# A change to a kernel

A Trainium2 kernel in raw Bass. Each change is traced through the code before it is run; then its result is given, and at the end why.

## The inputs

From the reference program:

~~~python
kernel_name = 'mk_macaron_d1_jaxref_r8_8e13c1'
~~~

The reference program's inputs, by name, type and shape:

~~~text
L0_attn_u: float32 [1, 1024, 256]
L0_attn_in_proj_w: float32 [1288, 256]
L0_attn_conv_w: float32 [768, 4]
L0_attn_conv_b: float32 [768]
L0_attn_dt_bias: float32 [8]
L0_attn_A_log: float32 [8]
L0_attn_D_skip: float32 [8]
L0_attn_norm_w: float32 [512]
L0_attn_out_proj_w: float32 [256, 512]
L0_ffn_gate_W_packed: int32 [2048, 128]
L0_ffn_gate_scales: float32 [2048, 8]
L0_ffn_up_W_packed: int32 [2048, 128]
L0_ffn_up_scales: float32 [2048, 8]
L0_ffn_down_W_packed: int32 [256, 1024]
L0_ffn_down_scales: float32 [256, 64]
~~~

## The kernel

This version passes the check below. Parts that the changes do not touch are left out, as marked.

~~~python
from contextlib import ExitStack
import numpy as np
import concourse.bass as bass
from concourse import mybir
P = 128
SEQ = 1024
D = 256
TILE = 256
TT = TILE // P
NT = SEQ // TILE
MLP = 2048
UNITS = MLP // P
CH = UNITS // 2
WCOL = 256
DI = 512
NH = 8
HD = DI // NH
CT = 6
TAPS = 4
NPROJ = 2 * DI + 2 * P + NH
EPS = 1e-5
F32 = mybir.dt.float32
F16 = mybir.dt.float16
I32 = mybir.dt.int32
U32 = mybir.dt.uint32
ALU = mybir.AluOpType
ACT = mybir.ActivationFunctionType
AX = mybir.AxisListType
ACTIVATION_BITS = 10
FFN_BITS = 12
PROJ_BITS = 14
HIDDEN_BITS = -8
SMALLEST = 2.0 ** -30
CODE_BITS = 14
LOG_TERMS = 6
DECAY_FLOOR = -60000.0
START_LEAD = 2
START_UNITS = ([(0, n) for n in range(START_LEAD)]
               + [u for n in range(START_LEAD, UNITS) for u in ((0, n), (1, n - START_LEAD))]
               + [(1, n) for n in range(UNITS - START_LEAD, UNITS)])
def unit_bank(q):
    return 1 if q == UNITS - 1 else q % 3
def start_bank(q):
    return q % 3
def before_in_bank(q, bank):
    earlier = [u for u in range(q) if bank(u) == bank(q)]
    return earlier[-1] if earlier else (-2, -1, -2)[bank(q)]
DOWN_LAG = 3
LARGEST_AT = 24
RING = 4
F, M = "f", "m"
class Order:
    def __init__(self, names):
        self.names = names.split()
        assert len(set(self.names)) == len(self.names)
    def after(self, name, tile):
        return tile * len(self.names) + self.names.index(name) + 1
    def all(self, tiles):
        return tiles * len(self.names)
PE_M = Order("dt xc0 xc1 xc2 z0 cum z1 seg0a seg0b bt cb seg1a seg1b xt0 off0 xt1 diag0 "
             "state0 off1 diag1 state1 yt0 out0 yt1 out1")
ACT_M = Order("xc0 spe xc1 xc2 th0 zt0 zh0 th1 zt1 zh1 th2 ex La0 Lb0 bt La1 Lb1 xt0 xt1 sq0 "
              "yh0 sq1 yh1")
CONV = [f"cv{p}_{k}" for p in range(3) for k in range(2 * TAPS)]
DVE_M = Order(" ".join(["v", "na"] + CONV[:8] + ["e2", "er", "r", "r2"]
# ... lines 66 to 69 left out
POOL_M = Order("Rh0 Rl0 Rh1 Rl1 M0 xD0 xe0 yx0 sd0 M1 xD1 xe1 yx1 sd1 ve0 rs0 yn0 ve1 rs1 yn1")
DVE_LN = Order("stats0 stats1 aggr0 aggr1 xn0 xn1 lo")
POOL_LN = Order("ve rstd")
PE_AT = {0: "dt xc0", 1: "xc1", 2: "xc2", 3: "z0 cum", 4: "z1", 5: "seg0a seg0b bt",
         6: "cb seg1a seg1b", 7: "xt0 off0", 8: "xt1 diag0", 9: "state0 off1", 10: "diag1 state1",
         12: "yt0", 13: "out0 LN_m", 14: "yt1 LN_f", 15: "out1"}
ACT_AT = {0: "xc0", 1: "spe xc1", 2: "xc2 th0", 3: "zt0 zh0 th1", 4: "zt1 zh1 th2",
          5: "ex La0 Lb0 bt", 6: "La1 Lb1", 7: "xt0", 8: "xt1", 10: "sq0", 12: "yh0 sq1",
          14: "LN_m yh1"}
DVE_AT = {0: "v na", 1: "cv0", 2: "soft xs0", 3: "cv1", 4: "cv2 halo xs1", 5: "xs2 zg0 zg1",
          6: "cb", 7: "xd0", 8: "off0 xd1", 9: "y0 g0 st0", 10: "off1 y1 g1 st1",
          11: "stats", 12: "scale", 13: "yl0 out0", 14: "LN_m yl1", 15: "out1"}
POOL_AT = {3: "Rh0 Rl0", 4: "Rh1 Rl1", 6: "M0", 7: "xD0 xe0", 8: "yx0 sd0 M1", 9: "xD1 xe1",
           10: "yx1 sd1", 11: "ve0 rs0 yn0 rstd", 12: "ve1 rs1 yn1"}
def steps(engine, step):
    with engine.Fori(1, NT + 1) as s:
        step(s, True, True)
    step(NT + 1, False, True)
    step(NT + 2, False, False)
def macaron(nc, x, packed, scales, w_in, conv_w, conv_b, dt_bias, A_log, D_skip, norm_w, w_out,
            consts, out):
    with ExitStack() as ctx:
        def sb(name, shape, dt=F32):
            return ctx.enter_context(nc.sbuf_tensor(name, shape, dt))
        def sem(name):
            return ctx.enter_context(nc.semaphore(name))
        gate_up = [ctx.enter_context(nc.psum_tensor(f"gate_up{b}", [P, 2, TILE], F32)) for b in range(3)]
        down = ctx.enter_context(nc.psum_tensor("down", [P, TT, D], F32))
        R = [ctx.enter_context(nc.psum_tensor(f"mixed{b}", [P, 512], F32)) for b in range(4)]
# ... lines 99 to 105 left out
        WORDS = 3 * WCOL
        early = sb("early", [P, 11 * WORDS])
        def part(at, n, dt=F32):
            return early[:, at:at + n].bitcast(dt) if dt != F32 else early[:, at:at + n]
        pk = part(0, 2 * WORDS, U32).rearrange("p (c n) -> p c n", c=2)
        sc = part(2 * WORDS, 2 * WORDS).rearrange("p (c n) -> p c n", c=2)
        t0, t1 = part(4 * WORDS, WORDS, U32), part(5 * WORDS, WORDS, U32)
        codes = part(6 * WORDS, WORDS, U32)
        wfull = part(7 * WORDS, 4 * WORDS).rearrange("p (c n) -> p c n", c=2)
        whi = sb("whi", [P, CH, 3, 2, WCOL], F16)
        wlo = sb("wlo", [P, CH, 3, 2, WCOL], F16)
# ... lines 117 to 137 left out
        def of_tile(buffer, t):
            at = (t % NT) * (TT * D)
            cols = buffer[:, at:at + TT * D] if isinstance(t, int) else buffer[:, bass.ds(at, TT * D)]
            return cols.rearrange("p (t d) -> p t d", t=TT)
# ... lines 142 to 153 left out
        HALO = TAPS - 1
# ... lines 155 to 159 left out
        MORE = 2 * CT * TILE
# ... lines 161 to 171 left out
        L = part(MORE, TT * NH * P).rearrange("p (q h l) -> p q h l", q=TT, h=NH)
# ... lines 173 to 186 left out
        yve = sb("yve", [P, TT])
        yrs = sb("yrs", [P, TT])
        yn = sb("yn", [P, TT, DI])
        yT_hi = sb("yT_hi", [P, 4, P], F16)
        yT_lo = sb("yT_lo", [P, 4, P], F16)
        s_sflat, s_cst, s_small, s_win, s_wout = map(sem, "sflat_in cst_in small_in win_in wout_in".split())
        s_chunk = [sem("chunk_in0"), sem("chunk_in1")]
        s_x = [sem("x0_in"), sem("x1_in"), sem("x_rest_in")]
        s_out = sem("out_stored")
        set_dve, set_pe, set_act, set_pool = map(sem, "setup_dve setup_pe setup_act setup_pool".split())
        s_decoded, s_full, s_whi, s_wlo, s_wlo_down = map(
            sem, "codes_ready wfull_ready whi_ready wlo_gate_up_ready wlo_down_ready".split())
        s_step = sem("decode_step")
        gu_done, gelu_done, hidden_done, hi_done, lo_done, down_done, pass_read = map(
            sem, "gate_up_done gelu_done hidden_done hidden_hi_done hidden_lo_done down_done pass_read".split())
        m_pe, m_act, m_dve, m_pool = map(sem, "mamba_pe mamba_act mamba_dve mamba_pool".split())
        ln_dve = {s: sem(f"ln_dve_{s}") for s in (F, M)}
        ln_pool = {s: sem(f"ln_pool_{s}") for s in (F, M)}
        ln_pe = {s: sem(f"ln_pe_{s}") for s in (F, M)}
        ln_act = {s: sem(f"ln_act_{s}") for s in (F, M)}
        m_ffn, m_in, m_out = (pw[:, n:n + 1] for n in range(3))
        r_ffn, r_in, r_out = (pw[:, 3 + n:4 + n] for n in range(3))
        f_code = pw[:, 6:7]
        c_gate = pw[:, 7:8]
        c_up = pw[:, 8:9]
        c_down = pw[:, 9:10]
# ... lines 213 to 217 left out
        m_cube = pw[:, 15:16]
        x_t = x.rearrange("o (n t p) d -> (o n) p t d", p=P, t=TT)
        out_t = out.rearrange("o (n t p) d -> (o n) p t d", p=P, t=TT)
        down_bank = [down, R[3][:, :].rearrange("p (t d) -> p t d", t=TT)]
        def unit_number(f, n):
            return START_UNITS.index((f, n)) if isinstance(f, int) and f < 2 else f * UNITS + n
        block = ctx.enter_context(nc.Block())
        @block.sync
        def _(sync):
            def chunk(c):
                if c >= 2:
                    sync.wait_ge(s_full, c - 1)
                sync.dma_start(pk[:, c % 2, :].bitcast(I32), packed[:, c]).then_inc(s_chunk[c % 2], 16)
                for b in range(8):
                    sync.dma_start(sc[16 * b:16 * b + 16, c % 2, :],
                                   scales[b, c].rearrange("m n -> (m n)").partition_broadcast(16)).then_inc(s_chunk[c % 2], 16)
            sync.dma_start(sflat[:], scales.rearrange("b c m n -> (b c m n)").rearrange("(p f) -> p f", p=P)).then_inc(s_sflat, 16)
            sync.dma_start(of_tile(ffn_in, 0), x_t[0]).then_inc(s_x[0], 16)
            sync.dma_start(cst[:], consts).then_inc(s_cst, 16)
            chunk(0)
            sync.dma_start(of_tile(ffn_in, 1), x_t[1]).then_inc(s_x[1], 16)
            chunk(1)
            for t in range(2, NT):
                sync.dma_start(of_tile(ffn_in, t), x_t[t]).then_inc(s_x[2], 16)
            sync.dma_start(cw[:], conv_w).then_inc(s_small, 16)
            sync.dma_start(cb[:], conv_b).then_inc(s_small, 16)
            sync.dma_start(nw[:], norm_w).then_inc(s_small, 16)
            for t in range(TT):
                sync.dma_start(dtb[:, t, :], dt_bias.partition_broadcast(P)).then_inc(s_small, 16)
                sync.dma_start(negA[:, t, :], A_log.partition_broadcast(P)).then_inc(s_small, 16)
            sync.dma_start(dsk[:], D_skip.partition_broadcast(P)).then_inc(s_small, 16)
            chunk(2)
            sync.dma_start(win, w_in).then_inc(s_win, 16)
            sync.dma_start(wout, w_out).then_inc(s_wout, 16)
            for c in range(3, CH):
                chunk(c)
            with sync.Fori(0, NT) as t:
                sync.wait_ge(pass_read, NT + 1 + t)
                sync.dma_start(out_t[bass.ds(t, 1)].rearrange("o p t d -> p (o t) d"), of_tile(ffn_out, t)).then_inc(s_out, 16)
            sync.wait_ge(s_out, 16 * NT)
        @block.tensor
        def _(pe):
            def layer_norm_transpose(s, index, bank, free, use=None):
                use = use or s
                pe.wait_ge(ln_dve[s], DVE_LN.after("xn1", index))
                for semaphore, value in free:
                    pe.wait_ge(semaphore, value)
                for t in range(TT):
                    for kk in range(2):
                        mm = nc.tensor.transpose(R[bank][:, kk * TILE + t * P:kk * TILE + (t + 1) * P],
                                                 xn[use][:, t, kk::2], ident)
                mm.then_inc(ln_pe[s], 1)
            def gate_up_unit(f, n, q, base, bank):
                start = base is None
                tokens = M if start and f == 1 else F
                if n == 0:
                    pe.wait_ge(ln_dve[F], DVE_LN.after("lo", f))
                before = before_in_bank(q, bank)
                if not start:
                    pe.wait_ge(hidden_done, base + before + 1)
                elif before >= 0:
                    pe.wait_ge(hidden_done, before + 1)
                if start and f == 0 and n % 2 == 0:
                    pe.wait_ge(s_wlo, n // 2 + 1)
                    pe.wait_ge(s_wlo_down, n // 2 + 1)
                c, e = n // 2, n % 2
                for mat in range(2):
                    o = gate_up[bank(q)][:, mat, :]
                    for kk in range(2):
                        hi = whi[:, c, mat, kk, e * P:(e + 1) * P]
                        lo = wlo[:, c, mat, kk, e * P:(e + 1) * P]
                        nc.tensor.matmul(o, hi, xT_hi[tokens][:, kk, :], start=(kk == 0), stop=False)
                        nc.tensor.matmul(o, hi, xT_lo[tokens][:, kk, :], start=False, stop=False)
                        mm = nc.tensor.matmul(o, lo, xT_hi[tokens][:, kk, :], start=False, stop=(kk == 1))
                mm.then_inc(gu_done, 1)
            def down_unit(f, n):
                pe.wait_ge(lo_done, unit_number(f, n) + 1)
                start = isinstance(f, int) and f < 2
                if n == 0 and not start:
                    pe.wait_ge(pass_read, f)
                c, e, place = n // 2, n % 2, unit_number(f, n) % RING if start else n % RING
                for t in range(TT):
# ... lines 300 to 308 left out
            def three(o, lhs, rhs, start, stop):
                nc.tensor.matmul(o, lhs[0], rhs[0], start=start, stop=False)
                nc.tensor.matmul(o, lhs[0], rhs[1], start=False, stop=False)
                return nc.tensor.matmul(o, lhs[1], rhs[0], start=False, stop=stop)
            def mamba(name, s):
                t = s - 1
                def act_did(event):
                    pe.wait_ge(m_act, ACT_M.after(event, t))
                def dve_did(event):
                    pe.wait_ge(m_dve, DVE_M.after(event, t))
                def pool_did(event):
                    pe.wait_ge(m_pool, POOL_M.after(event, t))
                q = int(name.rstrip("ab")[-1]) if name.rstrip("ab")[-1] in "0123456789" else 0
                tok = slice(q * P, (q + 1) * P)
                tokens = (xT_hi[M], xT_lo[M])
                if name == "dt":
                    pe.wait_ge(ln_dve[M], DVE_LN.after("lo", t))
                    cols = slice(DI + CT * P, NPROJ)
                    for b in range(TT):
# ... lines 328 to 331 left out
                elif name.startswith("xc"):
                    if q == 0:
                        pe.wait_ge(ln_dve[F], DVE_LN.after("lo", s + 1))
                    elif q == 2:
                        act_did("xc0")
# ... lines 337 to 343 left out
                elif name == "cum":
                    dve_did("dA")
                    pe.wait_ge(pass_read, s + 1)
                    for n, mat in enumerate((incl, ones, later)):
                        mm = nc.tensor.matmul(R[3][:, n * TT * NH:(n + 1) * TT * NH], mat, sp["dA"][:], start=True, stop=True)
# ... lines 349 to 379 left out
                elif name.startswith("off"):
                    if q == 0:
                        dve_did("cb")
                        pe.wait_ge(set_pool, 1)
                    else:
                        dve_did("st0")
# ... lines 386 to 418 left out
            def largest(g):
                w = 1 if g == 0 else 2
                pe.wait_ge(set_dve, SET_DVE_MAX[g])
                nc.tensor.transpose(R[1][0:w, 0:P], mx[:, g:g + w], ident).then_inc(set_pe, 1)
                pe.wait_ge(set_dve, SET_DVE_DIAG[g])
                nc.tensor.matmul(R[1][:, 256:256 + w], ones[0:w, :], mdiag[0:w, 0:w],
                                 start=True, stop=True).then_inc(set_pe, 1)
            pe.wait_ge(s_cst, 16)
            largest(0)
            layer_norm_transpose(F, 0, 0, [])
# ... lines 429 to 439 left out
            layer_norm_transpose(M, 0, 2, [(ln_dve[F], DVE_LN.after("lo", 1))])
            def step(s, with_mamba, next_ffn):
                f = s + 1
                for n in range(UNITS):
# ... lines 444 to 460 left out
        def _(act):
            def layer_norm_hi(s, index, bank, free, use=None):
                for semaphore, value in free:
                    act.wait_ge(semaphore, value)
                act.wait_ge(ln_pe[s], index + 1)
                nc.scalar.activation(xT_hi[use or s][:].rearrange("p k t -> p (k t)"), R[bank][:, :], ACT.Copy).then_inc(ln_act[s], 1)
            def mamba(name, t):
                def pe_did(event):
                    act.wait_ge(m_pe, PE_M.after(event, t))
                def dve_did(event, tile=t):
                    act.wait_ge(m_dve, DVE_M.after(event, tile))
# ... lines 472 to 512 left out
            def weight_hi(c):
                act.wait_ge(s_full, c + 1)
                nc.scalar.activation(whi[:, c, :, :, :].rearrange("p m k n -> p m n k"),
                                     wfull[:, c % 2, :].rearrange("p (m n k) -> p m n k", m=3, k=2), ACT.Copy).then_inc(s_whi, 1)
            def gelu_unit(number, bank):
                act.wait_ge(gu_done, number + 1)
                nc.scalar.activation(gelu[bank][:], gate_up[bank][:, 0, :], ACT.Gelu_apprx_tanh, scale=c_gate).then_inc(gelu_done, 1)
            def hi_unit(number, place, bank, first):
                act.wait_ge(hidden_done, number + 1)
                if not first:
                    act.wait_ge(down_done, number + 1 - RING)
                nc.scalar.activation(hid_hi[:, place, :], hidden[bank][:], ACT.Copy).then_inc(hi_done, 1)
            layer_norm_hi(F, 0, 0, [])
            weight_hi(0)
            for q, (f, n) in enumerate(START_UNITS):
                if (f, n) == (1, 0):
                    layer_norm_hi(F, 1, 2, [], use=M)
                for c in range(1, CH):
                    if q == max(0, 4 * c - 5):
                        weight_hi(c)
                gelu_unit(q, start_bank(q))
                if q >= 1:
                    hi_unit(q - 1, (q - 1) % RING, start_bank(q - 1), q - 1 < RING)
                if q == LARGEST_AT + 2:
                    act.wait_ge(set_dve, SET_DVE_POW[1])
                    act.wait_ge(s_small, 16 * (4 + 2 * TT))
                    nc.scalar.activation(negA[:], negA[:], ACT.Exp).then_inc(set_act, 1)
# ... lines 540 to 545 left out
            layer_norm_hi(M, 0, 2, [(gu_done, 2 * UNITS)])
            def step(s, with_mamba, next_ffn):
                f = s + 1
                for n in range(UNITS):
# ... lines 550 to 563 left out
        def _(dve):
            def wait_apart(semaphore, value):
                dve.wait_ge(semaphore, value)
                if not isinstance(value, int):
                    cell = next(spare_cells)
                    nc.vector.memset(spare_dve[:, cell:cell + 1], 0.0)
            def layer_norm_stats(s, index, use=None):
                use = use or s
                for t in range(TT):
                    nc.vector.bn_stats(stats[use][:, t, :], of_tile(ln_src[s], index)[:, t, :]).then_inc(ln_dve[s], 1)
            def layer_norm_aggregate(s, index, use=None):
                use = use or s
                wait_apart(ln_dve[s], DVE_LN.after("stats1", index))
                for t in range(TT):
                    nc.vector.bn_aggr(aggr[use][:, t, :], stats[use][:, t, :]).then_inc(ln_dve[s], 1)
            def layer_norm_scale(s, index, use=None):
                use = use or s
                dve.wait_ge(ln_pool[s], POOL_LN.after("rstd", index))
                for t in range(TT):
                    nc.vector.tensor_scalar(xn[use][:, t, :], of_tile(ln_src[s], index)[:, t, :], aggr[use][:, t, 0:1],
                                            rstd[use][:, t:t + 1], ALU.subtract, ALU.mult).then_inc(ln_dve[s], 1)
            def layer_norm_lo(s, index, bank, use=None):
                use = use or s
                dve.wait_ge(ln_act[s], index + 1)
                nc.vector.tensor_tensor(xT_lo[use][:].rearrange("p k t -> p (k t)"), R[bank][:, :],
                                        xT_hi[use][:].rearrange("p k t -> p (k t)"), ALU.subtract).then_inc(ln_dve[s], 1)
            def own(name, t):
                dve.wait_ge(m_dve, DVE_M.after(name, t))
# ... lines 592 to 632 left out
            def mamba(name, t):
                def pe_did(event):
                    dve.wait_ge(m_pe, PE_M.after(event, t))
                def act_did(event):
                    dve.wait_ge(m_act, ACT_M.after(event, t))
# ... lines 638 to 684 left out
                elif name.startswith("yl"):
                    act_did(f"yh{q}")
                    ins = nc.vector.tensor_tensor(yT_lo[:].rearrange("p c l -> p (c l)"), R[q][:, :],
                                                  yT_hi[:].rearrange("p c l -> p (c l)"), ALU.subtract)
                elif name.startswith("out"):
                    pe_did(f"out{q}")
                    ins = nc.vector.scalar_tensor_tensor(of_tile(ffn_in, t)[:, q, :], R[3][:, 0:D], c_out,
                                                         of_tile(ffn_out, t)[:, q, :], ALU.mult, ALU.add)
                ins.then_inc(m_dve, 1)
            def decode(c):
                dve.wait_ge(s_chunk[c % 2], 16 * 9 * (c // 2 + 1))
                nc.vector.tensor_scalar(t0, pk[:, c % 2, :], 0xFF, 12, ALU.bitwise_and, ALU.logical_shift_left).then_inc(s_step, 1)
                dve.wait_ge(s_step, 3 * c + 1)
                nc.vector.scalar_tensor_tensor(t1, pk[:, c % 2, :], 24, t0, ALU.logical_shift_left, ALU.bitwise_or).then_inc(s_step, 1)
                dve.wait_ge(s_step, 3 * c + 2)
                nc.vector.tensor_scalar(t0, t1, 3, 0x0E000E00, ALU.logical_shift_right, ALU.bitwise_and).then_inc(s_step, 1)
                dve.wait_ge(s_step, 3 * c + 3)
                nc.vector.scalar_tensor_tensor(codes, t1, 0x80008000, t0, ALU.bitwise_and, ALU.bitwise_or).then_inc(s_decoded, 1)
            def weight_full(c):
                dve.wait_ge(s_decoded, c + 1)
                if c >= 2:
                    dve.wait_ge(s_wlo, c - 1)
                    dve.wait_ge(s_wlo_down, c - 1)
                nc.vector.scalar_tensor_tensor(
                    wfull[:, c % 2, :].rearrange("p (n k) -> p n k", k=2),
                    codes.bitcast(F16).rearrange("p (n k) -> p n k", k=2), f_code,
                    sc[:, c % 2, :].rearrange("p (n o) -> p n o", o=1).to_broadcast([P, 3 * WCOL, 2]),
                    ALU.mult, ALU.mult).then_inc(s_full, 1)
            def weight_lo_down(c):
                dve.wait_ge(s_whi, c + 1)
                nc.vector.tensor_tensor(
                    wlo[:, c, 2, :, :].rearrange("p k n -> p n k"),
                    wfull[:, c % 2, :].rearrange("p (m n k) -> p m n k", m=3, k=2)[:, 2, :, :],
                    whi[:, c, 2, :, :].rearrange("p k n -> p n k"), ALU.subtract).then_inc(s_wlo_down, 1)
            def hidden_unit(number, bank, before):
                dve.wait_ge(gelu_done, number + 1)
                if before is not None:
                    dve.wait_ge(lo_done, before + 1)
                nc.vector.scalar_tensor_tensor(hidden[bank][:], gate_up[bank][:, 1, :], c_up, gelu[bank][:], ALU.mult, ALU.mult).then_inc(hidden_done, 1)
            def pass_end(f, units_done, bank=0):
                dve.wait_ge(down_done, units_done)
                flat = lambda ap: ap.rearrange("p t d -> p (t d)")
                nc.vector.scalar_tensor_tensor(flat(of_tile(ffn_out, f)), flat(down_bank[bank][:]), c_down,
                                               flat(of_tile(ffn_in, f)), ALU.mult, ALU.add).then_inc(pass_read, 1)
            done = [0]
            def chained(ins):
                done[0] += 1
                ins.then_inc(set_dve, 1)
                dve.wait_ge(set_dve, done[0])
            chained(nc.vector.memset(half[:], -0.5))
            chained(nc.vector.memset(xc[:, :, 0:HALO], 0.0))
            dve.wait_ge(s_sflat, 16)
            chained(nc.vector.tensor_reduce(mx[:, 0:1], sflat[:], AX.X, ALU.max, apply_absolute_value=True))
            assert done[0] == SET_DVE_MAX[0]
            dve.wait_ge(s_x[0], 16)
            layer_norm_stats(F, 0)
            layer_norm_aggregate(F, 0)
            def powers(g, w):
                dve.wait_ge(set_pe, 2 * g + 1)
                chained(nc.vector.tensor_reduce(mrow[0:w, 0:1], R[1][0:w, 0:P], AX.X, ALU.max))
                chained(nc.vector.tensor_scalar(mdiag[0:w, 0:w], ident[0:w, 0:w], mrow[0:w, 0:1], None, ALU.mult))
                assert done[0] == SET_DVE_DIAG[g]
                dve.wait_ge(set_pe, 2 * g + 2)
                chained(nc.vector.tensor_scalar(pw[:, g:g + w], R[1][:, 256:256 + w], SMALLEST, None, ALU.max))
                chained(nc.vector.tensor_scalar(pw[:, g:g + w].bitcast(U32), pw[:, g:g + w].bitcast(U32), 0x7F800000, None, ALU.bitwise_and))
                chained(nc.vector.reciprocal(pw[:, 3 + g:3 + g + w], pw[:, g:g + w]))
            dve.wait_ge(s_cst, 16)
            powers(0, 1)
            chained(nc.vector.tensor_scalar(f_code, r_ffn, 2.0 ** (CODE_BITS + FFN_BITS), None, ALU.mult))
            layer_norm_scale(F, 0)
            decode(0)
            weight_full(0)
            chained(nc.vector.tensor_scalar(c_gate, m_ffn, 2.0 ** -(FFN_BITS + ACTIVATION_BITS), None, ALU.mult))
            chained(nc.vector.tensor_scalar(c_up, r_ffn, 2.0 ** (HIDDEN_BITS - FFN_BITS - ACTIVATION_BITS), None, ALU.mult))
            chained(nc.vector.tensor_tensor(m_cube, m_ffn, m_ffn, ALU.mult))
            chained(nc.vector.tensor_tensor(m_cube, m_cube, m_ffn, ALU.mult))
            chained(nc.vector.tensor_scalar(c_down, m_cube, 0.5 * 2.0 ** -(FFN_BITS + HIDDEN_BITS), None, ALU.mult))
            assert done[0] == SET_DVE_POW[0], done
            layer_norm_lo(F, 0, 0)
            dve.wait_ge(s_x[1], 16)
            layer_norm_stats(F, 1, use=M)
            weight_lo_down(0)
            layer_norm_aggregate(F, 1, use=M)
            decode(1)
            weight_full(1)
            layer_norm_scale(F, 1, use=M)
            def setup_largest():
                dve.wait_ge(s_small, 16 * (4 + 2 * TT))
                dve.wait_ge(s_win, 16)
                dve.wait_ge(s_wout, 16)
                for k in range(4):
                    chained(nc.vector.tensor_scalar(wout[:, k, :], wout[:, k, :], nw[:, k:k + 1], None, ALU.mult))
                chained(nc.vector.tensor_scalar(cw[:], cw[:], 0.5, None, ALU.mult))
                chained(nc.vector.tensor_scalar(cb[:], cb[:], 0.5, None, ALU.mult))
                chained(nc.vector.tensor_copy(incl16[:], incl))
                chained(nc.vector.tensor_copy(later16[:], later))
                chained(nc.vector.tensor_reduce(mx[:, 1:2], win.rearrange("p k n -> p (k n)"), AX.X, ALU.max, apply_absolute_value=True))
                chained(nc.vector.tensor_reduce(mx[:, 2:3], wout.rearrange("p k n -> p (k n)"), AX.X, ALU.max, apply_absolute_value=True))
                chained(nc.vector.memset(pw[:, 13:15], 0.0))
                assert done[0] == SET_DVE_MAX[1], done
            def setup_powers():
                powers(1, 2)
                chained(nc.vector.tensor_scalar(pw[:, 13:15], pw[:, 4:6], 2.0 ** PROJ_BITS, None, ALU.mult))
                chained(nc.vector.tensor_scalar(c_in, m_in, 2.0 ** -(PROJ_BITS + ACTIVATION_BITS), None, ALU.mult))
                chained(nc.vector.tensor_scalar(c_in_half, m_in, 2.0 ** -(PROJ_BITS + ACTIVATION_BITS + 1), None, ALU.mult))
                chained(nc.vector.tensor_scalar(c_out, m_out, 2.0 ** -(PROJ_BITS + ACTIVATION_BITS), None, ALU.mult))
                assert done[0] == SET_DVE_POW[1], done
            def setup_lo():
                dve.wait_ge(set_act, 3)
                flat = lambda ap: ap.rearrange("p k n -> p (k n)")
                chained(nc.vector.scalar_tensor_tensor(flat(win_lo[:]), flat(win), f_in, flat(win_hi[:]), ALU.mult, ALU.subtract))
                chained(nc.vector.scalar_tensor_tensor(flat(wout_lo[:]), flat(wout), f_out, flat(wout_hi[:]), ALU.mult, ALU.subtract))
                assert done[0] == SET_DVE_END
            first_out = START_UNITS.index((0, UNITS - 1)) + DOWN_LAG
            for q, (f, n) in enumerate(START_UNITS):
                if (f, n) == (1, 0):
                    layer_norm_lo(F, 1, 2, use=M)
                for c in range(2, CH):
                    if q == max(0, 4 * c - 9):
                        decode(c)
                    if q == max(1, 4 * c - 8):
                        weight_full(c)
                for c in range(1, CH):
                    if q == max(0, 4 * c - 5):
                        weight_lo_down(c)
                before = before_in_bank(q, start_bank)
                hidden_unit(q, start_bank(q), before if before >= 0 else None)
                if q == LARGEST_AT:
                    setup_largest()
                    setup_powers()
                if q == LARGEST_AT + 4:
# ... lines 816 to 829 left out
            pass_end(1, 2 * UNITS, bank=1)
            def step(s, with_mamba, next_ffn):
                f = s + 1
                for n in range(UNITS):
# ... lines 834 to 863 left out
        def _(pool):
            def wait_apart(semaphore, value):
                pool.wait_ge(semaphore, value)
                if not isinstance(value, int):
                    cell = next(spare_cells)
                    nc.gpsimd.tensor_tensor(spare_pool[:, cell:cell + 1], half[:], half[:], ALU.add)
            def layer_norm_rstd(s, index, use=None):
                use = use or s
                wait_apart(ln_dve[s], DVE_LN.after("aggr1", index))
                g = 2.0 ** (-2 * ACTIVATION_BITS)
                nc.gpsimd.tensor_scalar(ve[use][:], aggr[use][:, :, 1], EPS, g, ALU.add, ALU.mult).then_inc(ln_pool[s], 1)
                pool.wait_ge(ln_pool[s], POOL_LN.after("ve", index))
                nc.gpsimd.tensor_tensor(rstd[use][:], ve[use][:], half[:].to_broadcast([P, TT]), ALU.pow).then_inc(ln_pool[s], 1)
            def mamba(name, t):
                def pe_did(event):
                    pool.wait_ge(m_pe, PE_M.after(event, t))
                def act_did(event):
                    pool.wait_ge(m_act, ACT_M.after(event, t))
                def dve_did(event):
                    pool.wait_ge(m_dve, DVE_M.after(event, t))
                q = int(name[-1])
                by_head = lambda ap: ap.rearrange("p (h d) -> p h d", h=NH)
# ... lines 886 to 902 left out
                elif name[:2] == "yx":
                    dve_did(f"off{q}")
                    pool.wait_ge(m_pool, POOL_M.after(f"xD{q}", t))
                    ins = nc.gpsimd.tensor_tensor(yo[:, q, :], yo[:, q, :], xD[:, q, :], ALU.add)
                elif name[:2] == "sd":
# ... lines 908 to 912 left out
                elif name[:2] == "rs":
                    pool.wait_ge(m_pool, POOL_M.after(f"ve{q}", t))
                    ins = nc.gpsimd.tensor_tensor(yrs[:, q:q + 1], yve[:, q:q + 1], half[:], ALU.pow)
                elif name[:2] == "yn":
                    wait_apart(m_pool, POOL_M.after(f"rs{q}", t))
                    ins = nc.gpsimd.tensor_scalar(yn[:, q, :], y[:, q, :], yrs[:, q:q + 1], 2.0 ** ACTIVATION_BITS, ALU.mult, ALU.mult)
                ins.then_inc(m_pool, 1)
            def lo_unit(number, place, bank):
                pool.wait_ge(hi_done, number + 1)
                nc.gpsimd.tensor_tensor(hid_lo[:, place, :], hidden[bank][:], hid_hi[:, place, :],
                                        ALU.subtract).then_inc(lo_done, 1)
            def weight_lo(c):
                pool.wait_ge(s_whi, c + 1)
                for mat in range(2):
                    ins = nc.gpsimd.tensor_tensor(
                        wlo[:, c, mat, :, :].rearrange("p k n -> p n k"),
                        wfull[:, c % 2, :].rearrange("p (m n k) -> p m n k", m=3, k=2)[:, mat, :, :],
                        whi[:, c, mat, :, :].rearrange("p k n -> p n k"), ALU.subtract)
                ins.then_inc(s_wlo, 1)
            nc.gpsimd.memset(state[:], 0.0).then_inc(set_pool, 1)
            pool.wait_ge(set_dve, 1)
            layer_norm_rstd(F, 0)
            weight_lo(0)
            layer_norm_rstd(F, 1, use=M)
            for q in range(2 * UNITS):
                for c in range(1, CH):
                    if q == max(0, 4 * c - 5):
                        weight_lo(c)
                if q >= 1:
                    lo_unit(q - 1, (q - 1) % RING, start_bank(q - 1))
                if q == LARGEST_AT + 4:
                    layer_norm_rstd(F, 2)
            layer_norm_rstd(M, 0)
            last = 2 * UNITS - 1
            lo_unit(last, last % RING, start_bank(last))
            def step(s, with_mamba, next_ffn):
                f = s + 1
                for n in range(UNITS):
# ... lines 951 to 962 left out
SET_DVE_MAX = (3, 25)
SET_DVE_DIAG = (5, 27)
SET_DVE_POW = (14, 34)
SET_DVE_END = 36
def kernel(L0_attn_u, L0_attn_in_proj_w, L0_attn_conv_w, L0_attn_conv_b, L0_attn_dt_bias, L0_attn_A_log,
# ... lines 968 to 971 left out
    def rows(a, last):
        return np.asarray(a).reshape(CH, P, 2, last).transpose(3, 0, 2, 1).reshape(last, CH, 2 * P)
    def cols(a, per):
        return np.asarray(a).reshape(D, CH, per).transpose(2, 1, 0)
    packed = np.stack([rows(L0_ffn_gate_W_packed, P), rows(L0_ffn_up_W_packed, P),
                       cols(L0_ffn_down_W_packed, P)], axis=2)
    scales = np.stack([rows(L0_ffn_gate_scales, 8), rows(L0_ffn_up_scales, 8),
                       cols(L0_ffn_down_scales, 8)], axis=2)
# ... lines 980 to 998 left out
    args = [nc.dram_tensor(k, v.shape, mybir.dt.from_np(v.dtype), kind="ExternalInput").ap() for k, v in arrays.items()]
    out = nc.dram_tensor("out", (1, SEQ, D), F32, kind="ExternalOutput").ap()
# ... lines 1001 to 1004 left out
~~~

## The check

Each version is built for the chip and then run in the instruction-level simulator with its race detector on. The run must end, and the outputs must be finite and agree with the reference within bounds. A version can fail by a data race, a semaphore race, a deadlock, NaN or inf, wrong values, a read of memory that it has not written, or a refusal by the build. The simulator fills memory that was never written with NaN and refuses most reads of bytes that still belong to an earlier tile.

## Change 1, to the kernel above

~~~diff
--- before.py
+++ after.py
@@ -34,10 +34,16 @@
 CODE_BITS = 14
 LOG_TERMS = 6
 DECAY_FLOOR = -60000.0
-START_LEAD = 2
-START_UNITS = ([(0, n) for n in range(START_LEAD)]
-               + [u for n in range(START_LEAD, UNITS) for u in ((0, n), (1, n - START_LEAD))]
-               + [(1, n) for n in range(UNITS - START_LEAD, UNITS)])
+START_UNITS = ([(f, n) for c in range(CH - 2) for f in range(2) for n in (2 * c, 2 * c + 1)]
+               + [(0, UNITS - 4), (0, UNITS - 3), (1, UNITS - 4), (0, UNITS - 2), (0, UNITS - 1),
+                  (1, UNITS - 3), (1, UNITS - 2), (1, UNITS - 1)])
+def first_unit(c):
+    return START_UNITS.index((0, 2 * c))
+def pool_matrices(c):
+    return min(c, 2)
+def lo_parts_done(c):
+    by_pool = sum(pool_matrices(b) for b in range(c + 1))
+    return by_pool, 3 * (c + 1) - by_pool
 def unit_bank(q):
     return 1 if q == UNITS - 1 else q % 3
 def start_bank(q):
@@ -190,12 +196,13 @@
         yT_hi = sb("yT_hi", [P, 4, P], F16)
         yT_lo = sb("yT_lo", [P, 4, P], F16)
         s_sflat, s_cst, s_small, s_win, s_wout = map(sem, "sflat_in cst_in small_in win_in wout_in".split())
-        s_chunk = [sem("chunk_in0"), sem("chunk_in1")]
+        s_words = [sem("words_in0"), sem("words_in1")]
+        s_scales = [sem("scales_in0"), sem("scales_in1")]
         s_x = [sem("x0_in"), sem("x1_in"), sem("x_rest_in")]
         s_out = sem("out_stored")
         set_dve, set_pe, set_act, set_pool = map(sem, "setup_dve setup_pe setup_act setup_pool".split())
-        s_decoded, s_full, s_whi, s_wlo, s_wlo_down = map(
-            sem, "codes_ready wfull_ready whi_ready wlo_gate_up_ready wlo_down_ready".split())
+        s_decoded, s_full, s_whi, s_wlo_pool, s_wlo_dve = map(
+            sem, "codes_ready wfull_ready whi_ready wlo_by_pool wlo_by_dve".split())
         s_step = sem("decode_step")
         gu_done, gelu_done, hidden_done, hi_done, lo_done, down_done, pass_read = map(
             sem, "gate_up_done gelu_done hidden_done hidden_hi_done hidden_lo_done down_done pass_read".split())
@@ -224,19 +231,27 @@
         block = ctx.enter_context(nc.Block())
         @block.sync
         def _(sync):
-            def chunk(c):
+            def words(c):
+                if c >= 2:
+                    sync.wait_ge(s_decoded, c - 1)
+                sync.dma_start(pk[:, c % 2, :].bitcast(I32), packed[:, c]).then_inc(s_words[c % 2], 16)
+            def chunk_scales(c):
                 if c >= 2:
                     sync.wait_ge(s_full, c - 1)
-                sync.dma_start(pk[:, c % 2, :].bitcast(I32), packed[:, c]).then_inc(s_chunk[c % 2], 16)
-                for b in range(8):
-                    sync.dma_start(sc[16 * b:16 * b + 16, c % 2, :],
-                                   scales[b, c].rearrange("m n -> (m n)").partition_broadcast(16)).then_inc(s_chunk[c % 2], 16)
+                sync.dma_start(sc[:, c % 2, :],
+                               scales[:, c].rearrange("b m (o n) -> b o (m n)", o=1).to_broadcast([8, 16, 3 * WCOL])
+                               ).then_inc(s_scales[c % 2], 16)
             sync.dma_start(sflat[:], scales.rearrange("b c m n -> (b c m n)").rearrange("(p f) -> p f", p=P)).then_inc(s_sflat, 16)
             sync.dma_start(of_tile(ffn_in, 0), x_t[0]).then_inc(s_x[0], 16)
+            words(0)
             sync.dma_start(cst[:], consts).then_inc(s_cst, 16)
-            chunk(0)
+            chunk_scales(0)
+            words(1)
+            chunk_scales(1)
             sync.dma_start(of_tile(ffn_in, 1), x_t[1]).then_inc(s_x[1], 16)
-            chunk(1)
+            words(2)
+            chunk_scales(2)
+            words(3)
             for t in range(2, NT):
                 sync.dma_start(of_tile(ffn_in, t), x_t[t]).then_inc(s_x[2], 16)
             sync.dma_start(cw[:], conv_w).then_inc(s_small, 16)
@@ -246,11 +261,12 @@
                 sync.dma_start(dtb[:, t, :], dt_bias.partition_broadcast(P)).then_inc(s_small, 16)
                 sync.dma_start(negA[:, t, :], A_log.partition_broadcast(P)).then_inc(s_small, 16)
             sync.dma_start(dsk[:], D_skip.partition_broadcast(P)).then_inc(s_small, 16)
-            chunk(2)
+            chunk_scales(3)
             sync.dma_start(win, w_in).then_inc(s_win, 16)
             sync.dma_start(wout, w_out).then_inc(s_wout, 16)
-            for c in range(3, CH):
-                chunk(c)
+            for c in range(4, CH):
+                words(c)
+                chunk_scales(c)
             with sync.Fori(0, NT) as t:
                 sync.wait_ge(pass_read, NT + 1 + t)
                 sync.dma_start(out_t[bass.ds(t, 1)].rearrange("o p t d -> p (o t) d"), of_tile(ffn_out, t)).then_inc(s_out, 16)
@@ -278,8 +294,10 @@
                 elif before >= 0:
                     pe.wait_ge(hidden_done, before + 1)
                 if start and f == 0 and n % 2 == 0:
-                    pe.wait_ge(s_wlo, n // 2 + 1)
-                    pe.wait_ge(s_wlo_down, n // 2 + 1)
+                    pool_lo, dve_lo = lo_parts_done(n // 2)
+                    if pool_lo:
+                        pe.wait_ge(s_wlo_pool, pool_lo)
+                    pe.wait_ge(s_wlo_dve, dve_lo)
                 c, e = n // 2, n % 2
                 for mat in range(2):
                     o = gate_up[bank(q)][:, mat, :]
@@ -528,7 +546,7 @@
                 if (f, n) == (1, 0):
                     layer_norm_hi(F, 1, 2, [], use=M)
                 for c in range(1, CH):
-                    if q == max(0, 4 * c - 5):
+                    if q == max(1, first_unit(c) - 6):
                         weight_hi(c)
                 gelu_unit(q, start_bank(q))
                 if q >= 1:
@@ -691,31 +709,40 @@
                     ins = nc.vector.scalar_tensor_tensor(of_tile(ffn_in, t)[:, q, :], R[3][:, 0:D], c_out,
                                                          of_tile(ffn_out, t)[:, q, :], ALU.mult, ALU.add)
                 ins.then_inc(m_dve, 1)
-            def decode(c):
-                dve.wait_ge(s_chunk[c % 2], 16 * 9 * (c // 2 + 1))
-                nc.vector.tensor_scalar(t0, pk[:, c % 2, :], 0xFF, 12, ALU.bitwise_and, ALU.logical_shift_left).then_inc(s_step, 1)
-                dve.wait_ge(s_step, 3 * c + 1)
-                nc.vector.scalar_tensor_tensor(t1, pk[:, c % 2, :], 24, t0, ALU.logical_shift_left, ALU.bitwise_or).then_inc(s_step, 1)
-                dve.wait_ge(s_step, 3 * c + 2)
-                nc.vector.tensor_scalar(t0, t1, 3, 0x0E000E00, ALU.logical_shift_right, ALU.bitwise_and).then_inc(s_step, 1)
-                dve.wait_ge(s_step, 3 * c + 3)
-                nc.vector.scalar_tensor_tensor(codes, t1, 0x80008000, t0, ALU.bitwise_and, ALU.bitwise_or).then_inc(s_decoded, 1)
+            def decode(c, steps):
+                for step in steps:
+                    if step == 0:
+                        dve.wait_ge(s_words[c % 2], 16 * (c // 2 + 1))
+                        ins = nc.vector.tensor_scalar(t0, pk[:, c % 2, :], 0xFF, 12, ALU.bitwise_and, ALU.logical_shift_left)
+                    else:
+                        dve.wait_ge(s_step, 3 * c + step)
+                        if step == 1:
+                            ins = nc.vector.scalar_tensor_tensor(t1, pk[:, c % 2, :], 24, t0, ALU.logical_shift_left, ALU.bitwise_or)
+                        elif step == 2:
+                            ins = nc.vector.tensor_scalar(t0, t1, 3, 0x0E000E00, ALU.logical_shift_right, ALU.bitwise_and)
+                        else:
+                            ins = nc.vector.scalar_tensor_tensor(codes, t1, 0x80008000, t0, ALU.bitwise_and, ALU.bitwise_or)
+                    ins.then_inc(s_decoded if step == 3 else s_step, 1)
             def weight_full(c):
                 dve.wait_ge(s_decoded, c + 1)
+                dve.wait_ge(s_scales[c % 2], 16 * (c // 2 + 1))
                 if c >= 2:
-                    dve.wait_ge(s_wlo, c - 1)
-                    dve.wait_ge(s_wlo_down, c - 1)
+                    pool_lo, dve_lo = lo_parts_done(c - 2)
+                    if pool_lo:
+                        dve.wait_ge(s_wlo_pool, pool_lo)
+                    dve.wait_ge(s_wlo_dve, dve_lo)
                 nc.vector.scalar_tensor_tensor(
                     wfull[:, c % 2, :].rearrange("p (n k) -> p n k", k=2),
                     codes.bitcast(F16).rearrange("p (n k) -> p n k", k=2), f_code,
                     sc[:, c % 2, :].rearrange("p (n o) -> p n o", o=1).to_broadcast([P, 3 * WCOL, 2]),
                     ALU.mult, ALU.mult).then_inc(s_full, 1)
-            def weight_lo_down(c):
+            def weight_lo_dve(c):
                 dve.wait_ge(s_whi, c + 1)
-                nc.vector.tensor_tensor(
-                    wlo[:, c, 2, :, :].rearrange("p k n -> p n k"),
-                    wfull[:, c % 2, :].rearrange("p (m n k) -> p m n k", m=3, k=2)[:, 2, :, :],
-                    whi[:, c, 2, :, :].rearrange("p k n -> p n k"), ALU.subtract).then_inc(s_wlo_down, 1)
+                for mat in range(pool_matrices(c), 3):
+                    nc.vector.tensor_tensor(
+                        wlo[:, c, mat, :, :].rearrange("p k n -> p n k"),
+                        wfull[:, c % 2, :].rearrange("p (m n k) -> p m n k", m=3, k=2)[:, mat, :, :],
+                        whi[:, c, mat, :, :].rearrange("p k n -> p n k"), ALU.subtract).then_inc(s_wlo_dve, 1)
             def hidden_unit(number, bank, before):
                 dve.wait_ge(gelu_done, number + 1)
                 if before is not None:
@@ -739,35 +766,41 @@
             dve.wait_ge(s_x[0], 16)
             layer_norm_stats(F, 0)
             layer_norm_aggregate(F, 0)
-            def powers(g, w):
+            def counted(ins):
+                done[0] += 1
+                ins.then_inc(set_dve, 1)
+            def largest_rows(g, w):
                 dve.wait_ge(set_pe, 2 * g + 1)
                 chained(nc.vector.tensor_reduce(mrow[0:w, 0:1], R[1][0:w, 0:P], AX.X, ALU.max))
                 chained(nc.vector.tensor_scalar(mdiag[0:w, 0:w], ident[0:w, 0:w], mrow[0:w, 0:1], None, ALU.mult))
                 assert done[0] == SET_DVE_DIAG[g]
+            def powers(g, w):
                 dve.wait_ge(set_pe, 2 * g + 2)
                 chained(nc.vector.tensor_scalar(pw[:, g:g + w], R[1][:, 256:256 + w], SMALLEST, None, ALU.max))
                 chained(nc.vector.tensor_scalar(pw[:, g:g + w].bitcast(U32), pw[:, g:g + w].bitcast(U32), 0x7F800000, None, ALU.bitwise_and))
                 chained(nc.vector.reciprocal(pw[:, 3 + g:3 + g + w], pw[:, g:g + w]))
             dve.wait_ge(s_cst, 16)
+            largest_rows(0, 1)
+            decode(0, range(4))
             powers(0, 1)
             chained(nc.vector.tensor_scalar(f_code, r_ffn, 2.0 ** (CODE_BITS + FFN_BITS), None, ALU.mult))
             layer_norm_scale(F, 0)
-            decode(0)
             weight_full(0)
-            chained(nc.vector.tensor_scalar(c_gate, m_ffn, 2.0 ** -(FFN_BITS + ACTIVATION_BITS), None, ALU.mult))
-            chained(nc.vector.tensor_scalar(c_up, r_ffn, 2.0 ** (HIDDEN_BITS - FFN_BITS - ACTIVATION_BITS), None, ALU.mult))
+            counted(nc.vector.tensor_scalar(c_gate, m_ffn, 2.0 ** -(FFN_BITS + ACTIVATION_BITS), None, ALU.mult))
             chained(nc.vector.tensor_tensor(m_cube, m_ffn, m_ffn, ALU.mult))
-            chained(nc.vector.tensor_tensor(m_cube, m_cube, m_ffn, ALU.mult))
-            chained(nc.vector.tensor_scalar(c_down, m_cube, 0.5 * 2.0 ** -(FFN_BITS + HIDDEN_BITS), None, ALU.mult))
-            assert done[0] == SET_DVE_POW[0], done
             layer_norm_lo(F, 0, 0)
             dve.wait_ge(s_x[1], 16)
             layer_norm_stats(F, 1, use=M)
-            weight_lo_down(0)
+            chained(nc.vector.tensor_tensor(m_cube, m_cube, m_ffn, ALU.mult))
+            weight_lo_dve(0)
+            counted(nc.vector.tensor_scalar(c_up, r_ffn, 2.0 ** (HIDDEN_BITS - FFN_BITS - ACTIVATION_BITS), None, ALU.mult))
+            counted(nc.vector.tensor_scalar(c_down, m_cube, 0.5 * 2.0 ** -(FFN_BITS + HIDDEN_BITS), None, ALU.mult))
             layer_norm_aggregate(F, 1, use=M)
-            decode(1)
+            assert done[0] == SET_DVE_POW[0], done
+            dve.wait_ge(set_dve, SET_DVE_POW[0])
+            decode(1, range(4))
+            layer_norm_scale(F, 1, use=M)
             weight_full(1)
-            layer_norm_scale(F, 1, use=M)
             def setup_largest():
                 dve.wait_ge(s_small, 16 * (4 + 2 * TT))
                 dve.wait_ge(s_win, 16)
@@ -783,6 +816,7 @@
                 chained(nc.vector.memset(pw[:, 13:15], 0.0))
                 assert done[0] == SET_DVE_MAX[1], done
             def setup_powers():
+                largest_rows(1, 2)
                 powers(1, 2)
                 chained(nc.vector.tensor_scalar(pw[:, 13:15], pw[:, 4:6], 2.0 ** PROJ_BITS, None, ALU.mult))
                 chained(nc.vector.tensor_scalar(c_in, m_in, 2.0 ** -(PROJ_BITS + ACTIVATION_BITS), None, ALU.mult))
@@ -800,13 +834,15 @@
                 if (f, n) == (1, 0):
                     layer_norm_lo(F, 1, 2, use=M)
                 for c in range(2, CH):
-                    if q == max(0, 4 * c - 9):
-                        decode(c)
-                    if q == max(1, 4 * c - 8):
+                    if q == max(0, first_unit(c) - 9):
+                        decode(c, (0, 1))
+                    if q == max(0, first_unit(c) - 8):
+                        decode(c, (2, 3))
+                    if q == first_unit(c) - 7:
                         weight_full(c)
                 for c in range(1, CH):
-                    if q == max(0, 4 * c - 5):
-                        weight_lo_down(c)
+                    if q == max(1, first_unit(c) - 5):
+                        weight_lo_dve(c)
                 before = before_in_bank(q, start_bank)
                 hidden_unit(q, start_bank(q), before if before >= 0 else None)
                 if q == LARGEST_AT:
@@ -921,23 +957,22 @@
                 pool.wait_ge(hi_done, number + 1)
                 nc.gpsimd.tensor_tensor(hid_lo[:, place, :], hidden[bank][:], hid_hi[:, place, :],
                                         ALU.subtract).then_inc(lo_done, 1)
-            def weight_lo(c):
-                pool.wait_ge(s_whi, c + 1)
-                for mat in range(2):
-                    ins = nc.gpsimd.tensor_tensor(
-                        wlo[:, c, mat, :, :].rearrange("p k n -> p n k"),
-                        wfull[:, c % 2, :].rearrange("p (m n k) -> p m n k", m=3, k=2)[:, mat, :, :],
-                        whi[:, c, mat, :, :].rearrange("p k n -> p n k"), ALU.subtract)
-                ins.then_inc(s_wlo, 1)
+            def weight_lo_pool(c, mat):
+                if mat == 0:
+                    pool.wait_ge(s_whi, c + 1)
+                nc.gpsimd.tensor_tensor(
+                    wlo[:, c, mat, :, :].rearrange("p k n -> p n k"),
+                    wfull[:, c % 2, :].rearrange("p (m n k) -> p m n k", m=3, k=2)[:, mat, :, :],
+                    whi[:, c, mat, :, :].rearrange("p k n -> p n k"), ALU.subtract).then_inc(s_wlo_pool, 1)
             nc.gpsimd.memset(state[:], 0.0).then_inc(set_pool, 1)
             pool.wait_ge(set_dve, 1)
             layer_norm_rstd(F, 0)
-            weight_lo(0)
             layer_norm_rstd(F, 1, use=M)
             for q in range(2 * UNITS):
                 for c in range(1, CH):
-                    if q == max(0, 4 * c - 5):
-                        weight_lo(c)
+                    for mat in range(pool_matrices(c)):
+                        if q == max(0, first_unit(c) - 5 + mat):
+                            weight_lo_pool(c, mat)
                 if q >= 1:
                     lo_unit(q - 1, (q - 1) % RING, start_bank(q - 1))
                 if q == LARGEST_AT + 4:
~~~

### Trace

1. The diff in order.
 - `START_UNITS` is rebuilt; `START_LEAD` goes; `first_unit`, `pool_matrices`, `lo_parts_done` are new.
 - `s_chunk` splits into `s_words` and `s_scales`; `s_wlo`/`s_wlo_down` become `s_wlo_pool`/`s_wlo_dve`.
 - Sync: `words` and `chunk_scales` replace `chunk`; eight scale DMAs become one; queue order changes.
 - PE: the wait before chunk c uses `lo_parts_done`.
 - ACT: `weight_hi` moves to `max(1, first_unit(c) - 6)`.
 - DVE: `decode` takes steps; `weight_full` gains a scales wait; `weight_lo_dve` covers 3, 2 or 1 matrices; `powers` splits; `counted` appears; set-up order and loop places change.
 - Pool: `weight_lo_pool` works per matrix; `weight_lo(0)` goes.

2. Schedule. CH=8, UNITS=16. Six rounds of four give q 0..23. Then q24 (0,12), 25 (0,13), 26 (1,12), 27 (0,14), 28 (0,15), 29 (1,13), 30 (1,14), 31 (1,15). Each unit occurs once, 32 in all, and n rises within each f. `first_unit` is 0,4,8,12,16,20,24,27. Old index of (0,15) was 2+2*13=28; it is 28 now, so `first_out` stays 31.

3. Do the places still come in a usable order?
 - decode steps 0,1 at q: c2 0, c3 3, c4 7, c5 11, c6 15, c7 18.
 - decode steps 2,3: c2 0, c3 4, c4 8, c5 12, c6 16, c7 19.
 - full: c2 1, c3 5, c4 9, c5 13, c6 17, c7 20.
 - hi (ACT): c1 1, c2 2, c3 6, c4 10, c5 14, c6 18, c7 21.
 - lo on DVE: c1 1, c2 3, c3 7, c4 11, c5 15, c6 19, c7 22.
 - lo on Pool: c1 q0; c2 3,4; c3 7,8; on to c7 22,23.
 
 PE needs chunk 1 at q=4 and chunk 7 at q=27. Every chunk is decoded, filled, split and ready in that order, with no chunk skipped.

4. Lo counts. Pool totals by chunk are 0,1,3,5,7,9,11,13; DVE totals 3,5,6,7,8,9,10,11. `lo_parts_done(2)` gives 3 and 9-3=6; for c=7 it gives 13 and 24-13=11. `weight_lo_dve` increments inside its loop over `range(pool_matrices(c), 3)`: 3, 2, then 1. Pool increments once per matrix. Each semaphore has one incrementing engine. The counts agree.

5. Is `wfull` overwritten too soon? `weight_full(2)` writes half 0 at q=1 after `s_wlo_dve` >= 3. Those three subtractions came after `dve.wait_ge(s_whi, 1)`, so ACT's read is finished too. `weight_full(3)` waits for 1 and 5. `weight_full(7)` at q=20 waits for 9 and 9, which Pool reaches at its q=16 and DVE at q=15. The Pool value also implies its `s_whi` wait. Both readers are covered.

6. Is there a cycle in the first trips? DVE q=0 decodes chunk 2 and takes `hidden_unit(0)`, needing gelu 0. PE unit 0 needs only `s_wlo_dve` 3, incremented before the loop. DVE q=1 waits in `weight_lo_dve(1)` for `s_whi` 2; ACT does `weight_hi(1)` at q=1 after `gelu_unit(0)` and needs `s_full` 2, incremented before the loop. Pool q=0 waits on the same value and holds nothing DVE needs first.
 At q=2, ACT's `layer_norm_hi(F, 1, ...)` waits on the PE transpose, whose input `layer_norm_scale(F, 1, use=M)` precedes the loop; `weight_hi(2)` then wants `s_full` 3 from DVE q=1. DVE's `layer_norm_lo` at q=2 follows ACT. The transpose call in PE's start loop is left out. No cycle shows.
 Middle trip: c=4 is full at DVE q=9, hi at ACT q=10, lo at q=11 and 12, used at q=16. End: c=7 full 20, hi 21, lo 22/23, used 27. `hidden_unit(22)` needs `lo_done` 20, which Pool has posted before q=22. These close.

7. Sync queue. `words(2)` needs `s_decoded` 1, `chunk_scales(2)` needs `s_full` 1, `words(3)` needs `s_decoded` 2. Decode 1 needs x tile 1 and words 1, both queued earlier. `chunk_scales(3)` needs `s_full` 2, from before the loop. `words(4)` wants `s_decoded` 3 (DVE q=0), and `chunk_scales(4)` `s_full` 3 (q=1), which needs scales 2, already queued. Scales 7 wants `s_full` 6, q=13. No block.

8. Can two DMAs fill one semaphore ambiguously? The Trainium skill's DMA page warns that two DMAs in flight on one semaphore can meet a wait early. `words(2)` starts only after `s_decoded` 1, and decode 0 waited for `s_words[0]` >= 16. `chunk_scales(2)` follows `s_full` 1, after the wait for 16. At most one is in flight per `s_words` or `s_scales` semaphore; decode 2 waits for 32. The same gates protect `pk` (steps 0 and 1 read it, step 3 signals later) and `sc`.

9. Scratch `t0`, `t1`, `codes` across the split decode. Decode 3 step 0 at q=3 overwrites `t0`; decode 2 step 3 was confirmed by `weight_full(2)`'s `s_decoded` wait. Decode 7 step 0 at q=18 follows `weight_full(6)` at 17; its step 3 at q=19 writes `codes` after a wait on `s_step` 24, incremented by a DVE instruction later than that read. For chunk 2, `weight_full(1)` now immediately precedes decode 2; steps 0..2 and their waits lie between it and the new `codes`. `s_step` grows 3 per chunk, matching `3 * c + step`. The loop variable `step` is local to `decode`.

10. `set_dve`. 3 at mx; 4,5 in `largest_rows` (DIAG 5); 6,7,8; `f_code` 9; `c_gate` 10; `m_cube` 11 and 12; `c_up` 13; `c_down` 14 = POW. Is a dropped wait needed? `chained` at 11 needs all eleven increments, so `c_gate` is complete before `layer_norm_lo(F, 0, 0)`, which PE awaits before `gu_done` and thus before ACT's gelu. `c_down` reads `m_cube` after the wait for 12. `c_up` and `c_down` are covered by `dve.wait_ge(set_dve, SET_DVE_POW[0])` before any `hidden_unit`. Second group: `largest_rows(1, 2)` takes 26,27; powers 28..30; four more give 34. All assertions hold.

11. LN counts. `ln_dve[F]` sequence remains stats, aggr, xn, lo for index 0, then stats, aggr, xn before the loop and lo at q=2. Moving the scale before `weight_full(1)` keeps it after the rstd wait.

12. The new scales DMA. `scales` is (8, 8, 3, 256); `scales[:, c]` is [8,3,256]; the rearrange gives [8,1,768] and the broadcast [8,16,768], 98304 elements, matching [128,768]. Flat order sends block b to partitions 16b..16b+15, as before. The zero step is on the source, which the DMA page permits. The destination steps partitions only in dim 0. Ranks differ (3 against 2); the Trainium skill does not say whether the builder requires equal shapes. This remains an uncertainty, not a fault shown.

13. Banks and accumulation. `before_in_bank` gives q-3; f=0 uses `down`, f=1 uses `R[3]`. PE gates chunk c at (0,2c), before (1,2c): q24 before q26, q27 before q30. The accumulation flags in `down_unit` are left out.

14. Weighing. No printed line yields a race, cycle or miscount. The riskiest accesses are the single scales DMA, whose reads are closed by `dve.wait_ge(s_scales[c % 2], 16 * (c // 2 + 1))`, and the `wfull` rewrite at q=1, now closed by the `s_wlo_dve` wait for 3. The remaining risk is a shape refusal by the build. The forecast is that the version will pass.

Verdict before the run: it passes the check (chance of passing: 80 in 100).

### Result

The version passed the check.

## Why change 1 passed

A near version deadlocked:

~~~text
DeadlockException: Deadlock detected!
simulate(): machine quiescent with 76 timeline(s) still parked — deadlock:
  core 0 I-132: parked on SemWait { wait: SyncWait { sync_type: semaphore, id: 121, ant_name: Some("wlo_by_dve"), wait_mode: sem_ge_imm, wait_value: Some(3), wait_reg: None }, receive_overhead_ns: 29 }
~~~

From that version to this one (the hunks that bear on the fault; 3 others are left out):

~~~diff
--- before.py
+++ after.py
@@ -782,17 +787,18 @@
             layer_norm_scale(F, 0)
             weight_full(0)
-            chained(nc.vector.tensor_scalar(c_gate, m_ffn, 2.0 ** -(FFN_BITS + ACTIVATION_BITS), None, ALU.mult))
-            chained(nc.vector.tensor_scalar(c_up, r_ffn, 2.0 ** (HIDDEN_BITS - FFN_BITS - ACTIVATION_BITS), None, ALU.mult))
+            counted(nc.vector.tensor_scalar(c_gate, m_ffn, 2.0 ** -(FFN_BITS + ACTIVATION_BITS), None, ALU.mult))
             chained(nc.vector.tensor_tensor(m_cube, m_ffn, m_ffn, ALU.mult))
-            chained(nc.vector.tensor_tensor(m_cube, m_cube, m_ffn, ALU.mult))
-            chained(nc.vector.tensor_scalar(c_down, m_cube, 0.5 * 2.0 ** -(FFN_BITS + HIDDEN_BITS), None, ALU.mult))
-            assert done[0] == SET_DVE_POW[0], done
+            layer_norm_lo(F, 0, 0)
             dve.wait_ge(s_x[1], 16)
             layer_norm_stats(F, 1, use=M)
+            chained(nc.vector.tensor_tensor(m_cube, m_cube, m_ffn, ALU.mult))
+            weight_lo_dve(0)
+            counted(nc.vector.tensor_scalar(c_up, r_ffn, 2.0 ** (HIDDEN_BITS - FFN_BITS - ACTIVATION_BITS), None, ALU.mult))
+            counted(nc.vector.tensor_scalar(c_down, m_cube, 0.5 * 2.0 ** -(FFN_BITS + HIDDEN_BITS), None, ALU.mult))
             layer_norm_aggregate(F, 1, use=M)
-            layer_norm_lo(F, 0, 0)
-            weight_lo_dve(0)
+            assert done[0] == SET_DVE_POW[0], done
+            dve.wait_ge(set_dve, SET_DVE_POW[0])
+            decode(1, range(4))
             layer_norm_scale(F, 1, use=M)
-            decode(1, range(4))
             weight_full(1)
             def setup_largest():
~~~

The fragile place is the DVE set-up order. `DVE_LN` has seven events per index, and each instruction adds only 1 to `ln_dve[F]`, so the count is right only if index 0 ends before index 1 begins.

In the passing version stats, aggr and xn of index 0 give 6, and `layer_norm_lo(F, 0, 0)` gives 7. `layer_norm_stats(F, 1, use=M)` then gives 9. `layer_norm_aggregate(F, 1, use=M)` waits for `DVE_LN.after("stats1", 1)`, which is 7 + 2 = 9, so it is met.

The near version called `layer_norm_aggregate(F, 1, use=M)` before `layer_norm_lo(F, 0, 0)`. The count stood at 6 + 2 = 8 while the DVE waited for 9. The missing increment was its own later instruction, so it stopped for ever, and `weight_lo_dve(0)` behind it never ran.

PE's wait for `after("lo", 0)` = 7 was met early by a stats increment. It then parked on `wlo_by_dve` at 3, which likely is the printed I-132. The message names only that victim; the DVE wait follows from the code. The deciding rule, a counting semaphore tied to program order, comes from the code.

The later line order, with `layer_norm_lo(F, 0, 0)` ahead of both the index 1 stats and the aggregate, prevents this.

On a chip. No chip run of this version is shown, and a pass in the simulator leaves that open.

The trace in hindsight. The forecast was right. Step 11 decided it by giving the order lo of index 0, then stats of index 1, though it never worked out the wait value 9 against the count, and step 14 ranked other accesses as riskier. Step 6 is false in "PE unit 0 needs only `s_wlo_dve` 3": for n == 0 it also waits for `ln_dve[F]` at `DVE_LN.after("lo", 0)`, which is 7, met before the DVE loop. The pass settles step 12's doubt: the build accepts the scales DMA with ranks 3 and 2. Step 13's claim that f=0 uses `down` rests on left-out lines, as does step 6's PE transpose call. Its "`before_in_bank` gives q-3" holds only from q=3 on: the first three units get -2, -1 and -2, which the start code treats as no earlier unit.

To carry over. When set-up calls that share one counting semaphore are reordered, recount it at every wait on the engine that also increments it: a wait computed from a fixed event order can need an increment queued behind itself.
